# Start-up schedule of the first query/key projections: finer interleaving of x normalisation, transposes, hi/lo splits and the first four products across the scalar, tensor and vector engines

A Trainium2 kernel in raw Bass, reviewed for correctness before it was run.

## The reference

~~~python
import numpy as np
import jax
import jax.numpy as jnp
def _softmax(x, axis=-1):
    return jax.nn.softmax(x, axis=axis)
def _gelu(x):
    return jax.nn.gelu(x, approximate=True)
def _silu(x):
    return jax.nn.silu(x)
def _sigmoid(x):
    return jax.nn.sigmoid(x)
def _layernorm(x, axis=-1, eps=1e-05):
    m = jnp.mean(x, axis=axis, keepdims=True)
    v = jnp.var(x, axis=axis, keepdims=True)
    return (x - m) / jnp.sqrt(v + eps)
def _scatter_add(tgt, idx, src, axis=0):
    return tgt.at[idx].add(src)
def _segment_sum(src, seg, n):
    return jax.ops.segment_sum(src, seg, n)
kernel_name = 'mk_sandwich_d1_jaxref_r8_c21502'
def setup_inputs(seed: int=0):
    np.random.seed(seed)
    _w = jnp.asarray
    def _L0_attn_setup():
        import jax, jax.numpy as jnp
        import numpy as np
        Q_DIM = 512
        N_HEADS = 32
        HEAD_DIM = 128
        INNER = N_HEADS * HEAD_DIM
        EPS = 1e-06
        def rms_norm(x, w):
            xf = x.astype(jnp.float32)
            var = jnp.mean(xf * xf, axis=-1, keepdims=True)
            return (w.astype(jnp.float32) * xf * jax.lax.rsqrt(var + EPS)).astype(x.dtype)
        key = jax.random.key(seed)
        ks = jax.random.split(key, 12)
        s = 1.0 / np.sqrt(Q_DIM)
        return {'hidden_states': jax.random.normal(ks[0], (2, 256, Q_DIM), dtype=jnp.float32), 'Wq': jax.random.normal(ks[1], (Q_DIM, INNER), dtype=jnp.float32) * s, 'bq': jnp.zeros((INNER,), dtype=jnp.float32), 'Wk': jax.random.normal(ks[2], (Q_DIM, INNER), dtype=jnp.float32) * s, 'bk': jnp.zeros((INNER,), dtype=jnp.float32), 'Wv': jax.random.normal(ks[3], (Q_DIM, INNER), dtype=jnp.float32) * s, 'bv': jnp.zeros((INNER,), dtype=jnp.float32), 'Wo': jax.random.normal(ks[4], (INNER, Q_DIM), dtype=jnp.float32) * s, 'bo': jnp.zeros((Q_DIM,), dtype=jnp.float32), 'gq': jnp.ones((INNER,), dtype=jnp.float32), 'gk': jnp.ones((INNER,), dtype=jnp.float32)}
    _L0_attn_in = _L0_attn_setup()
    def _L0_ffn_setup():
        import jax, jax.numpy as jnp
        import numpy as np
        MAX_THRESHOLD = 1.0 / 8.0
        SCALING = 32.0 / 16.0
        key = jax.random.key(seed)
        ks = jax.random.split(key, 8)
        B_, S, D, O, E, R = (4, 256, 512, 512, 8, 16)
        sd = 1.0 / np.sqrt(D)
        return {'x': jax.random.normal(ks[0], (B_, S, D), jnp.float32), 'W_base': jax.random.normal(ks[1], (O, D), jnp.float32) * sd, 'b_base': jax.random.normal(ks[2], (O,), jnp.float32) * 0.01, 'W_gate': jax.random.normal(ks[3], (E, D), jnp.float32) * sd, 'W_thr': jax.random.normal(ks[4], (1, D), jnp.float32) * sd, 'b_thr': jax.random.normal(ks[5], (1,), jnp.float32) * 0.01, 'A': jax.random.normal(ks[6], (E, R, D), jnp.float32) * sd, 'B': jax.random.normal(ks[7], (O,), jnp.float32)[None, :, None] * jnp.zeros((E, O, R), jnp.float32) + jax.random.normal(jax.random.fold_in(key, 7), (E, O, R), jnp.float32) * (1.0 / np.sqrt(R))}
    _L0_ffn_in = _L0_ffn_setup()
    _d = {'L0_attn_hidden_states': _L0_attn_in['hidden_states'], 'L0_attn_Wq': _L0_attn_in['Wq'], 'L0_attn_bq': _L0_attn_in['bq'], 'L0_attn_Wk': _L0_attn_in['Wk'], 'L0_attn_bk': _L0_attn_in['bk'], 'L0_attn_Wv': _L0_attn_in['Wv'], 'L0_attn_bv': _L0_attn_in['bv'], 'L0_attn_Wo': _L0_attn_in['Wo'], 'L0_attn_bo': _L0_attn_in['bo'], 'L0_attn_gq': _L0_attn_in['gq'], 'L0_attn_gk': _L0_attn_in['gk'], 'L0_ffn_W_base': _L0_ffn_in['W_base'], 'L0_ffn_b_base': _L0_ffn_in['b_base'], 'L0_ffn_W_gate': _L0_ffn_in['W_gate'], 'L0_ffn_W_thr': _L0_ffn_in['W_thr'], 'L0_ffn_b_thr': _L0_ffn_in['b_thr'], 'L0_ffn_A': _L0_ffn_in['A'], 'L0_ffn_B': _L0_ffn_in['B']}
    _x0 = _d['L0_attn_hidden_states']
    _d['L0_attn_hidden_states'] = jax.random.normal(jax.random.fold_in(jax.random.key(seed), 1), (2, 512, 512), dtype=_x0.dtype)
    del _x0
    return _d
def reference(L0_attn_hidden_states, L0_attn_Wq, L0_attn_bq, L0_attn_Wk, L0_attn_bk, L0_attn_Wv, L0_attn_bv, L0_attn_Wo, L0_attn_bo, L0_attn_gq, L0_attn_gk, L0_ffn_W_base, L0_ffn_b_base, L0_ffn_W_gate, L0_ffn_W_thr, L0_ffn_b_thr, L0_ffn_A, L0_ffn_B):
    def _L0_attn_ref(hidden_states, Wq, bq, Wk, bk, Wv, bv, Wo, bo, gq, gk):
        import jax, jax.numpy as jnp
        import numpy as np
        Q_DIM = 512
        N_HEADS = 32
        HEAD_DIM = 128
        INNER = N_HEADS * HEAD_DIM
        EPS = 1e-06
        def rms_norm(x, w):
            xf = x.astype(jnp.float32)
            var = jnp.mean(xf * xf, axis=-1, keepdims=True)
            return (w.astype(jnp.float32) * xf * jax.lax.rsqrt(var + EPS)).astype(x.dtype)
        B, S, _ = hidden_states.shape
        q = hidden_states @ Wq + bq
        k = hidden_states @ Wk + bk
        v = hidden_states @ Wv + bv
        q = rms_norm(q, gq)
        k = rms_norm(k, gk)
        q = q.reshape(B, S, N_HEADS, HEAD_DIM).transpose(0, 2, 1, 3)
        k = k.reshape(B, S, N_HEADS, HEAD_DIM).transpose(0, 2, 1, 3)
        v = v.reshape(B, S, N_HEADS, HEAD_DIM).transpose(0, 2, 1, 3)
        scale = 1.0 / np.sqrt(HEAD_DIM)
        attn = jnp.einsum('bhqd,bhkd->bhqk', q.astype(jnp.float32), k.astype(jnp.float32)) * scale
        attn = jax.nn.softmax(attn, axis=-1)
        out = jnp.einsum('bhqk,bhkd->bhqd', attn, v.astype(jnp.float32))
        out = out.transpose(0, 2, 1, 3).reshape(B, S, INNER).astype(hidden_states.dtype)
        return out @ Wo + bo
    def _L0_ffn_ref(x, W_base, b_base, W_gate, W_thr, b_thr, A, B):
        import jax, jax.numpy as jnp
        import numpy as np
        MAX_THRESHOLD = 1.0 / 8.0
        SCALING = 32.0 / 16.0
        base = jnp.einsum('bsd,od->bso', x, W_base) + b_base
        D = x.shape[-1]
        xf = x.reshape(-1, D)
        gate_logits = jax.nn.softmax(xf @ W_gate.T, axis=-1)
        thresholds = jax.nn.sigmoid(xf @ W_thr.T + b_thr) * MAX_THRESHOLD
        adapted = gate_logits - thresholds
        selected = (adapted >= 0).astype(x.dtype)
        weights = adapted * selected
        wsum = jnp.sum(weights, axis=-1, keepdims=True)
        wsum = jnp.where(wsum == 0, jnp.ones_like(wsum), wsum)
        weights = weights / wsum
        h = jnp.einsum('nd,erd->ner', xf, A)
        moe = jnp.einsum('ner,ne,eor->no', h, weights, B) * SCALING
        out = base + moe.reshape(base.shape)
        return out
    x = L0_attn_hidden_states
    x = x + _layernorm(_L0_attn_ref(_layernorm(x, axis=-1), L0_attn_Wq, L0_attn_bq, L0_attn_Wk, L0_attn_bk, L0_attn_Wv, L0_attn_bv, L0_attn_Wo, L0_attn_bo, L0_attn_gq, L0_attn_gk), axis=-1)
    x = x + _layernorm(_L0_ffn_ref(_layernorm(x, axis=-1), L0_ffn_W_base, L0_ffn_b_base, L0_ffn_W_gate, L0_ffn_W_thr, L0_ffn_b_thr, L0_ffn_A, L0_ffn_B), axis=-1)
    return x
_drawn_inputs = setup_inputs
def setup_inputs(seed=0):
    import zlib
    import numpy as np
    out = dict(_drawn_inputs(seed))
    spreads = {'L0_attn_bq': (0.0, 0.1),
     'L0_attn_bk': (0.0, 0.8),
     'L0_attn_bv': (0.0, 0.1),
     'L0_attn_bo': (0.0, 0.1),
     'L0_attn_gq': (1.0, 0.2),
     'L0_attn_gk': (1.0, 0.2)}
    factors = {'L0_ffn_b_base': 8.0}
    for name, (base, spread) in spreads.items():
        noise = np.random.default_rng([zlib.crc32(name.encode()), seed]).standard_normal(out[name].shape)
        drawn = base * np.exp(spread * noise) if base else spread * noise
        out[name] = jnp.asarray(drawn.astype(out[name].dtype))
    for name, factor in factors.items():
        out[name] = (out[name] * factor).astype(out[name].dtype)
    return out
~~~

## The kernel before

This version passed the check below.

Parts that the change does not touch are left out, as marked.

~~~python
from contextlib import ExitStack
import concourse.bass as bass
from concourse import mybir
F32 = mybir.dt.float32
F32R = mybir.dt.float32r
F16 = mybir.dt.float16
ALU = mybir.AluOpType
ACT = mybir.ActivationFunctionType
AX = mybir.AxisListType
P = 128
def build(nc, x, w_qk, w_vo, tables, bo, w_base, w_in, b_t, b_base, b_thr, out):
    NT = x.shape[0]
    D = x.shape[2]
    C = D // P
    HEADS = w_qk.shape[0]
    INNER = HEADS * P
    PAIRS = HEADS // 2
    TB = NT // 2
    S = TB * P
    TOK = NT * P
    E = 8
    R = P // E
    IN = P + E + 1
    WIDE = 2 * P
    IN_STEP = w_in.shape[2]
    LN_EPS, RMS_EPS = 1e-5, 1e-6
    SCORE_SCALE = float(P) ** -0.5
    assert C == TB == 4 and S == 512
    BY_BATCH = [(par, g) for b in range(2) for par in range(2) for g in (2 * b, 2 * b + 1)]
    vo_top_scratch = nc.dram_tensor("vo_top_scratch", [2, P], F32, kind="Internal").ap()
    qk_top_scratch = nc.dram_tensor("qk_top_scratch", [HEADS, P, 2], F32, kind="Internal").ap()
    ffn_top_scratch = nc.dram_tensor("ffn_top_scratch", [1, P, 4], F32, kind="Internal").ap()
    q_k_scratch = nc.dram_tensor("q_k_scratch", [HEADS, 2, P, 2, S], F32, kind="Internal").ap()
    with ExitStack() as ctx:
        def sb(name, shape, dt=F32, stack=ctx):
            return stack.enter_context(nc.sbuf_tensor(name, shape, dt))
        def sem(name):
            return ctx.enter_context(nc.semaphore(name))
        ps = ctx.enter_context(nc.psum_tensor("ps", [P, 8, 512], F32))
        SCORE, YB, VB, OB = 0, 4, 6, 7
        X_UP, W_UP, QK_UP, P_UP = 2.0 ** 10, 2.0 ** 14, 2.0 ** 9, 2.0 ** 14
        V_DOWN = 2.0 ** 15 / (D * W_UP * X_UP)
        Q_DOWN = 2.0 ** 14 / (D * W_UP * X_UP)
        O_DOWN = 0.5 / P_UP
        H_DOWN = 2.0 ** 15 / (2 * D * W_UP * X_UP)
        B_UP = W_UP * X_UP * V_DOWN * 0.5 / W_UP
        LEAST = 1e-20
        X = (0, 1, 2, 3, 2, 3, 6, 7)
        SUMS = (5, 5, 7, 1)
        Z = ((4, 5, 6, 7), (7, 6, 7, 6))
        HIDDEN = (2, 2)
        BASE = ((0, 1, 4, 5), (7, 6, 0, 1))
        HW = (3, 4)
        LAST = (1, 2)
# ... lines 55 to 310 left out
        def _(sp):
# ... lines 312 to 345 left out
            def phase_a(i, o, weights=True, unit=3, more=None):
                h, par = 4 * i + o, o % 2
                if weights:
                    sp.wait_ge(wa_lo_ready, 2 * h + 4)
                    load_wa(h + 5, (o + 1) % 4)
                if unit:
# ... lines 352 to 355 left out
                store_qk(h, par, 1, 2 * h + 2)
            sp.wait_ge(wa_lo_ready, 2)
            load_wa(4, 0)
            sp.wait_ge(wa_lo_ready, 4)
            load_wa(5, 1)
            sp.wait_ge(x_turned, NT)
            sp.dma_start(y[:, NT - 1, :], bo).then_inc(y_set, 16)
            store_qk(0, 0, 0, 1)
            store_tops(4, 0)
            sp.wait_ge(wa_lo_ready, 6)
            load_wa(6, 2)
            load_tops(4, 0)
# ... lines 368 to 489 left out
        def _(pool):
# ... lines 491 to 548 left out
            with pool.Fori(1, PAIRS - 1) as i:
                phase_a(i)
            def add_squares(pos, done):
                par, g = BY_BATCH[pos]
                w, cols = g % 2, slice(g // 2 * S, (g // 2 + 1) * S)
                pool.wait_ge(acc_ready, done)
                pool.wait_ge(sq_ready, 8 * (PAIRS - 1) + pos + 1)
                pool.tensor_tensor(acc[:, w, cols], acc[:, w, cols], squares[:, par, w, cols],
                                   ALU.add).then_inc(acc_ready, 1)
# ... lines 558 to 571 left out
            ADDED = 4 * HEADS + 4
# ... lines 573 to 651 left out
                pool.wait_ge(y_shifted, t + 1)
                pool.wait_ge(ffn_normed, t + 1)
                pool.tensor_tensor(y[:, t, :], y[:, t, :], x_again(t), ALU.add).then_inc(out_ready[0], 1)
            ln_roots(1, 0, TB)
            ln_roots(2, 0, TB)
            ln_roots(1, TB, TB)
            ln_roots(2, TB, TB)
            ln_roots(3, 0, TB)
            add_ffn(2)
            add_ffn(3)
            ln_roots(3, TB, 1)
            ln_roots(3, TB + 1, 1)
            ln_roots(3, TB + 2, 1)
            add_ffn(TB + 1)
            add_ffn(TB + 2)
            ln_roots(3, NT - 1, 1)
        @block.scalar
        def _(act):
            def high_wa(h, slot):
                act.wait_ge(qk_up_ready, h + 1)
                for w in range(2):
                    act.activation(wa_hi[:, slot, w], wa_stage[:, slot, w], ACT.Copy,
                                   scale=qk_up[:, slot, w:w + 1]).then_inc(wa_hi_ready, 1)
            def norm_x(*tiles):
                for t in tiles:
                    act.wait_ge(nmr_ready, t // 2 + 1)
                    act.activation(y[:, t, :], y[:, t, :], ACT.Identity, bias=nmr[:, 0, t:t + 1],
                                   scale=rstd[:, 0, t:t + 1]).then_inc(x_normed[0], 1)
            def high_x(b):
                for t in range(TB * b, TB * b + TB):
                    act.wait_ge(x_turned, t + 1)
                    act.activation(xh[:, :, t * P:(t + 1) * P],
                                   ps[:, X[t], :].rearrange("p (c n) -> p c n", c=C), ACT.Copy,
                                   scale=X_UP).then_inc(xh_ready, 1)
            norm_x(0)
            norm_x(2)
            high_x(0)
            high_wa(0, 0)
            high_wa(1, 1)
            norm_x(4)
            norm_x(6)
            high_x(1)
            act.wait_ge(tab_loaded, 16)
            def bias_columns(h, par):
                act.activation(q_k_bias[:, par, :], tab[:, 0:2, bass.ds(h, 1)].rearrange(
                    "p w a -> p (w a)"), ACT.Copy, scale=X_UP).then_inc(bias_ready, 1)
            def square(par, g, slot, count):
                w, b = g % 2, g // 2
                act.wait_ge(qk_product, count)
                act.activation(squares[:, par, w, b * S:(b + 1) * S], ps[:, 4 * par + g, :],
                               ACT.Square, bias=q_k_bias[:, par, w:w + 1],
                               scale=qk_down[:, slot, w:w + 1]).then_inc(sq_ready, 1)
            def query(par, g, slot):
                b = g // 2
                act.activation(q_s[:, par, b * S:(b + 1) * S], ps[:, 4 * par + g, :], ACT.Identity,
                               bias=q_b[:, slot:slot + 1], scale=Q_DOWN).then_inc(q_s_ready, 1)
                act.activation(pair(qk_out[:, par, b, 1, :])[:, 0, :], ps[:, 4 * par + g, :], ACT.Identity,
                               bias=q_b[:, slot:slot + 1], scale=Q_DOWN).then_inc(q_hi_ready, 1)
            def item(par, g, slot, count):
                square(par, g, slot, count)
                if g % 2 == 0:
                    query(par, g, slot)
            bias_columns(0, 0)
            bias_columns(1, 1)
            act.wait_ge(bias_ready, 2)
            for pos, (par, g) in enumerate(BY_BATCH):
                if pos == 0 or pos == 2:
                    act.wait_ge(q_b_ready, par + 1)
                item(par, g, par, pos + 1)
                if pos == 3:
                    high_wa(2, 2)
                if pos == 5:
                    high_wa(3, 3)
            def store_tops(h, par):
# ... lines 726 to 736 left out
            def phase_a(i, o, tops=True, top=True):
# ... lines 738 to 743 left out
                for g in range(4):
# ... lines 745 to 750 left out
                    item(par, g, o % 4, 4 * h + g + 1)
                    if g == 0 and tops:
                        load_tops(h + 3, 1 - par)
                    if g == 1 and top:
                        store_tops(h + 4, par)
            def split_wv(pair, slot, c):
                act.activation(wv_hi[:, slot, c:c + 2, :], wv_stage[:, c:c + 2, :],
                               ACT.Copy, scale=v_up[:, :]).then_inc(wv_hi_ready, 1)
            def split_wo(pair, slot, h):
                act.activation(wo_hi[:, slot, h, :], wo_stage[:, h, :], ACT.Copy,
                               scale=o_up[:, :]).then_inc(wo_hi_ready, 1)
            with act.Fori(1, PAIRS // 2 - 1) as i:
                for o in range(-2, 2):
# ... lines 764 to 779 left out
            def evacuate_v(item, tile, bank):
                act.wait_ge(v_product, item)
                act.activation(vh[:, tile:tile + 2, :], ps[:, bank, :].rearrange("p (t n) -> p t n", t=2),
                               ACT.Copy, scale=V_DOWN).then_inc(vh_ready, 1)
            def high_k(s, m):
                act.wait_ge(qk_scaled, m + 1)
                act.activation(k_hi[:, s % 2, :], qk_in[:, s, 0, :], ACT.Copy).then_inc(qk_hi_ready, 1)
            def spread(b, bank):
                act.wait_ge(rms_spread, b + 1)
                act.activation(factors(b), ps[:, bank, :], ACT.Copy, scale=QK_UP).then_inc(rms_row_ready, 1)
            high_k(0, 0)
            spread(0, 4)
# ... lines 792 to 794 left out
            def evacuate_o(h, s, n):
                act.wait_ge(o_product, n + 1)
                act.sem_inc(o_begun, 1)
                act.activation(o_t[:, s % 2, :], ps[:, OB, :], ACT.Identity, bias=tab[:, 4, bass.ds(h, 1)],
                               scale=O_DOWN).then_inc(o_t_ready, 1)
            def last_high(h):
                bank = (OB, VB)[h]
# ... lines 802 to 804 left out
                act.activation(ps[:, bank, :], ps[:, bank, :], ACT.Identity,
                               bias=tab[:, 4, HEADS - 2 + h:HEADS - 1 + h], scale=O_DOWN).then_inc(last_scaled, 1)
                act.wait_ge(last_scaled, h + 1)
                act.activation(oth[:, h, S:2 * S], ps[:, bank, :], ACT.Copy).then_inc(last_high_ready, 1)
# ... lines 809 to 814 left out
            def exponentials(n, sl, i):
                act.wait_ge(max_ready, 4 * n + i + 1)
                act.activation(ps[:, SCORE + i, :], ps[:, SCORE + i, :], ACT.Exp, bias=neg_max[:, sl, i:i + 1],
                               scale=-1.0, accum_out=row_sum[:, sl, i:i + 1]).then_inc(exp_ready, 1)
            def high_halves(n, sl, i, first=False):
                if i == 0:
# ... lines 821 to 823 left out
                act.activation(pair_q[:, 0, i, :], ps[:, SCORE + i, :], ACT.Identity,
                               scale=row_inv[:, sl, i:i + 1]).then_inc(high_ready, 1)
            def output(p, s):
                evacuate_o(2 * p + s % 2 - (0 if s >= 2 else 2), (s - 2) % 4, 4 * p + s - 2)
# ... lines 828 to 909 left out
            def high_base(*chunks):
                def some():
                    act.wait_ge(ffn_by_ready, 1)
                    for c in chunks:
                        act.activation(wb_hi[:, c, :], wb_stage[:, c, :], ACT.Copy,
                                       scale=wb_up[:, :]).then_inc(ffn_hi_ready, 1)
                return some
            def high_others():
                act.activation(bt_hi[:, :], bt_stage[:, :], ACT.Copy, scale=bt_up[:, :]).then_inc(ffn_hi_ready, 1)
                act.activation(in_hi[:, :, 0:IN], in_stage[:, :, 0:IN], ACT.Copy,
                               scale=ffn_by[:, 1:2]).then_inc(ffn_hi_ready, 1)
            step(PAIRS - 1, 0, 1, high_base(0, 1))
            step(PAIRS - 1, 1, 1, high_base(2, 3))
# ... lines 923 to 929 left out
            def make_z(b):
                act.wait_ge(nmr_ready, 6 + 2 * b)
                for k in range(0, TB, 2):
# ... lines 933 to 935 left out
                    act.activation(z[:, k, :], y[:, t, :], ACT.Identity, bias=nmr[:, 2, t:t + 1],
                                   scale=rstd[:, 2, t:t + 1]).then_inc(z_ready[0], 1)
            def high_z(b, tiles):
                for t in (TB * b + k for k in tiles):
                    act.wait_ge(z_turned, t + 1)
                    act.activation(zh[:, :, t * P:(t + 1) * P],
                                   ps[:, Z[b][t % TB], :].rearrange("p (c n) -> p c n", c=C),
                                   ACT.Copy, scale=X_UP).then_inc(zh_ready, 1)
            def gate_exps(b):
                gb = slice(TB * b, TB * b + TB)
                act.wait_ge(gate_in, 2 * b + 1)
                act.activation(g_e[:, gb, :], g_e[:, gb, :], ACT.Exp, scale=ffn_by[:, 2:3]).then_inc(gate_exp, 1)
                act.wait_ge(gate_in, 2 * b + 2)
                act.activation(g_s[:, 1, gb], g_s[:, 0, gb], ACT.Exp, scale=-1.0).then_inc(gate_exp, 1)
            def high_hw(b):
                act.wait_ge(hw_turned, b + 1)
                act.activation(hw_hi[:, b, :], ps[:, HW[b], :], ACT.Copy, scale=H_DOWN).then_inc(hw_hi_ready, 1)
            def norm_ffn(t, count):
                act.wait_ge(nmr_ready, count)
                act.activation(x_again(t), x_again(t), ACT.Identity, bias=nmr[:, 3, t:t + 1],
                               scale=rstd[:, 3, t:t + 1]).then_inc(ffn_normed, 1)
            step(PAIRS - 1, 3, 1, nothing, value=False, prepare=False, between=high_others)
            for t in range(TB):
# ... lines 959 to 987 left out
        @block.tensor
        def _(pe):
            def three(outp, lhs, rhs, first, last):
                pe.matmul(outp, lhs[0], rhs[0], start=first, stop=False)
                pe.matmul(outp, lhs[0], rhs[1], start=False, stop=False)
                return pe.matmul(outp, lhs[1], rhs[0], start=False, stop=last)
            pe.wait_ge(const_ready, 5)
            def in_between(bank, count):
                for _ in range(count):
                    pe.matmul(ps[:, bank, :], oth[:, 0, 0:P], wo_hi[:, 1, 0, :], start=True, stop=True)
            def of_constants(bank, count):
                for _ in range(count):
                    pe.matmul(ps[:, bank, 0:2 * P], ident[:, :].bitcast(F16)[:, 0:P], ones[:, :].bitcast(F16),
                              start=True, stop=True)
            def largest_sums(h):
                pe.wait_ge(qk_top_ready, h + 1)
                pe.matmul(ps[:, SUMS[h], 2 * h:2 * h + 2], ones[:, :], qk_top[:, h % 2, :],
                          start=True, stop=True).then_inc(qk_top_summed, 1)
            def turn_tables():
                pe.wait_ge(gain_step, 1)
                pe.transpose(ps[0:HEADS, 6, 0:P], tab[:, 3, :], ident[:, :])
                pe.transpose(ps[0:HEADS, 6, P:2 * P], tab[:, 0, :], ident[:, :]).then_inc(gain_turned, 1)
            def spread_tops():
                pe.wait_ge(gain_step, 4)
                pe.matmul(ps[:, 7, 0:2 * HEADS], ones[0:HEADS, :],
                          gain_diag[0:HEADS, :, :].rearrange("p w h -> p (w h)"),
                          start=True, stop=True).then_inc(gains_spread, 1)
            def turn_x(b):
                for t in range(TB * b, TB * b + TB):
                    pe.wait_ge(x_normed[t % 2], t // 2 + 1)
                    for c in range(C):
                        ins = pe.transpose(ps[:, X[t], c * P:(c + 1) * P], y[:, t, c * P:(c + 1) * P], ident[:, :])
                    ins.then_inc(x_turned, 1)
            def q_or_k(par, g, slot):
                w, b = g % 2, g // 2
                cols = slice(b * S, (b + 1) * S)
                for c in range(C):
                    ins = three(ps[:, 4 * par + g, :], (wa_hi[:, slot, w, c], wa_lo[:, slot, w, c]),
                                (xh[:, c, cols], xl[:, c, cols]), c == 0, c == C - 1)
                ins.then_inc(qk_product, 1)
            of_constants(4, 24)
            turn_x(0)
            largest_sums(0)
            of_constants(4, 12)
            pe.wait_ge(xl_ready, TB)
            for pos, (par, g) in enumerate(BY_BATCH):
                if pos < 4:
                    pe.wait_ge(wa_lo_ready, pos + 1)
                if pos == 3:
                    pe.wait_ge(exp_scale_ready, 3)
                    turn_x(1)
                if pos == 4:
                    pe.wait_ge(xl_ready, NT)
                    largest_sums(2)
                if pos == 6:
                    pe.wait_ge(k_out_ready, 1)
                    largest_sums(3)
                if pos == 7:
                    pe.wait_ge(qk_down_ready, 6)
                q_or_k(par, g, par)
                if pos == 0:
                    largest_sums(1)
                    turn_tables()
                if pos == 1:
                    spread_tops()
            def phase_a(i, o):
                h, par = 4 * i + o, o % 2
                pe.wait_ge(wa_lo_ready, 2 * h + 1)
                pe.sem_inc(pe_begun, 1)
                pe.wait_ge(k_out_ready, 2 * h - 3)
                q_or_k(par, 0, o % 4)
                pe.wait_ge(wa_lo_ready, 2 * h + 2)
                q_or_k(par, 1, o % 4)
                pe.wait_ge(k_out_ready, 2 * h - 1)
                q_or_k(par, 2, o % 4)
                q_or_k(par, 3, o % 4)
            pe.wait_ge(qk_down_ready, 8)
            with pe.Fori(1, PAIRS // 2) as i:
                for o in range(-2, 2):
                    phase_a(i, o)
            def v_item(slot, tile, bank):
                for k in range(2):
                    cols = slice((tile + k) * P, (tile + k + 1) * P)
                    for c in range(C):
                        ins = three(ps[:, bank, 2 * P * k:2 * P * (k + 1)], (xh[:, c, cols], xl[:, c, cols]),
                                    (wv_hi[:, slot, c], wv_lo[:, slot, c]), c == 0, c == C - 1)
                ins.then_inc(v_product, 1)
            def column_sums(b, bank):
                for w in range(2):
                    for t in range(TB):
                        col = NT * b + TB * w + t
                        tok = slice((TB * b + t) * P, (TB * b + t + 1) * P)
                        ins = pe.matmul(ps[:, bank, col:col + 1], acc[:, w, tok], ones[:, 0:1],
                                        start=True, stop=True)
                ins.then_inc(col_sums, 1)
            def spread(b, bank):
                pe.wait_ge(rms_ready, b + 1)
                for k in range(TB):
                    col = NT * b + TB + k
                    ins = pe.matmul(ps[:, bank, k * P:(k + 1) * P], rms[:, col:col + 1].broadcast_to([P, P]),
                                    ident[:, :], start=True, stop=True)
                ins.then_inc(rms_spread, 1)
            for pos, (par, g) in enumerate(BY_BATCH):
                if pos == 0 or pos == 2:
                    pe.wait_ge(wa_lo_ready, 2 * (HEADS - 1 + par))
                if pos % 2 == 0:
                    pe.wait_ge(k_out_ready, 2 * (HEADS - 3 + par) - 1 + g // 2)
                if pos < 7:
                    q_or_k(par, g, 2 + par)
                if pos == 4:
                    pe.wait_ge(acc_ready, 4 * HEADS + 3)
                    column_sums(0, 0)
                if pos == 5:
                    spread(0, 4)
            pe.wait_ge(k_out_ready, 2 * HEADS - 1)
            pe.wait_ge(var_ready, 5)
            def y_item(slot, tile, bank):
                cols = slice(tile * P, (tile + 1) * P)
                for h in range(2):
                    ins = three(ps[:, bank, :], (oth[:, h, cols], otl[:, h, cols]),
                                (wo_hi[:, slot, h, :], wo_lo[:, slot, h, :]), h == 0, h == 1)
                ins.then_inc(y_product, 1)
            def scores(n, s, first=False):
                sl = s % 2
# ... lines 1112 to 1118 left out
            def attend(n, sl, b, bank=OB):
# ... lines 1120 to 1122 left out
                for k in range(TB):
                    ins = three(ps[:, bank, :], (vh[:, TB * b + k, d], vl[:, TB * b + k, d]),
                                (pair_k[:, sl, 0, :, k, :], pair_k[:, sl, 1, :, k, :]), k == 0, k == TB - 1)
                ins.then_inc(o_product, 1)
            def rows(p, s, par, n, wait=True):
                pair, slot = (p, par) if s == 3 else (p - 1, 1 - par)
# ... lines 1129 to 1189 left out
            N = 4 * PAIRS - 2
# ... lines 1191 to 1217 left out
            for k in range(TB):
                ins = pe.matmul(ps[:, VB, :], vh[:, TB + k, P:2 * P], pair_k[:, 1, 1, :, k, :],
                                start=False, stop=k == TB - 1)
            ins.then_inc(o_product, 1)
            def last_rows(h):
                for t in range(TB):
# ... lines 1224 to 1226 left out
                    if h == 1:
                        ins.then_inc(y_product, 1)
            pe.wait_ge(last_low_ready, 1)
            pe.wait_ge(y_added, 2 * N - 1)
# ... lines 1231 to 1233 left out
            in_between(OB, 6)
            def turn_z(b, tiles):
                for k in tiles:
                    pe.wait_ge(z_ready[k % 2], 2 * b + k // 2 + 1)
                    for c in range(C):
                        ins = pe.transpose(ps[:, Z[b][k], c * P:(c + 1) * P],
                                           z[:, k, c * P:(c + 1) * P], ident[:, :])
                    ins.then_inc(z_turned, 1)
            def hidden(b, tiles):
                for k in tiles:
                    t = TB * b + k
# ... lines 1245 to 1250 left out
                    if k == TB - 1:
                        ins.then_inc(hidden_ready, 1)
            def base(b, k, parts=range(C)):
                cols = slice((TB * b + k) * P, (TB * b + k + 1) * P)
# ... lines 1255 to 1257 left out
            def turn_hw(b):
                pe.wait_ge(hw_ready, b + 1)
                for k in range(TB):
                    ins = pe.transpose(ps[:, HW[b], k * P:(k + 1) * P], hw[:, b, k * P:(k + 1) * P], ident[:, :])
                ins.then_inc(hw_turned, 1)
            def experts(b, k):
                pe.wait_ge(hw_lo_ready, b + 1)
# ... lines 1265 to 1304 left out
        def _(dve):
            links, measured, roots = [0], [0], [0]
            def link(ins):
                links[0] += 1
                ins.then_inc(chain, 1)
                dve.wait_ge(chain, links[0])
            def y_tile(t):
# ... lines 1312 to 1314 left out
            def tile_moments(stage, t):
                measured[0] += 1
                dve.wait_ge(stats_ready, measured[0])
                dve.bn_aggr(mv[:, stage, t, :], stats[:, stage, t, :]).then_inc(mv_ready, 1)
            def moments(src, stage, tiles, before=None):
                for j, t in enumerate(tiles):
                    if before:
# ... lines 1322 to 1331 left out
            def wait_roots():
                roots[0] += 1
                dve.wait_ge(rstd_ready, roots[0])
            def offsets(stage, t, k):
                tiles = slice(t, t + k)
                wait_roots()
                dve.scalar_tensor_tensor(out=nmr[:, stage, tiles], in0=mv[:, stage, tiles, 0], scalar=-1.0,
                                         in1=rstd[:, stage, tiles], op0=ALU.mult,
                                         op1=ALU.mult).then_inc(nmr_ready, 1)
            def largest_qk(h, par, slot, count, first=False):
# ... lines 1342 to 1353 left out
            def inverses_up(h, par):
                dve.wait_ge(qk_down_ready, 2 * h + 2)
                dve.reciprocal(qk_up[:, par, :], qk_down[:, par, :]).then_inc(qk_up_ready, 1)
            def query_bias(h, par):
                dve.wait_ge(qk_up_ready, h + 1)
                dve.sem_inc(col_begun, 1)
                dve.tensor_scalar(q_b[:, par:par + 1], tab[:, 0, bass.ds(h, 1)], qk_up[:, par, 0:1], X_UP * Q_DOWN,
                                  ALU.mult, ALU.mult).then_inc(q_b_ready, 1)
            def key_columns(h, par):
# ... lines 1363 to 1365 left out
                                  ALU.mult).then_inc(k_cols_ready, 1)
                dve.tensor_scalar(exp_scale[:, bass.ds(h, 1)], exp_scale[:, bass.ds(h, 1)], qk_down[:, par, 0:1],
                                  None, ALU.mult).then_inc(k_cols_ready, 1)
            def first_factors(h):
                dve.wait_ge(qk_top_summed, h + 1)
                for w in range(2):
                    least = least_q[:, h:h + 1] if h >= 2 and w == 0 else LEAST
                    dve.tensor_scalar(qk_down[:, h, w:w + 1], ps[:, SUMS[h], 2 * h + w:2 * h + w + 1], least,
                                      1.0 / W_UP, ALU.max, ALU.mult).then_inc(qk_down_ready, 1)
                dve.sem_inc(qk_most_ready, 1)
                inverses_up(h, h)
                if h >= 2:
                    query_bias(h, h)
                    key_columns(h, h)
            def next_factors(h, par, slot):
                dve.wait_ge(qk_tops_loaded, 16 * (h - 3))
                dve.tensor_reduce(qk_most[:, slot, :], qk_tops[:, par].rearrange("p q w -> p w q"), AX.X,
                                  ALU.max).then_inc(qk_most_ready, 1)
                dve.wait_ge(qk_most_ready, h + 1)
                dve.sem_inc(col_begun, 1)
                dve.tensor_scalar(qk_down[:, slot, 0:1], qk_most[:, slot, 0:1], least_q[:, bass.ds(h, 1)], 1.0 / W_UP,
                                  ALU.max, ALU.mult).then_inc(qk_down_ready, 1)
                dve.tensor_scalar(qk_down[:, slot, 1:2], qk_most[:, slot, 1:2], LEAST, 1.0 / W_UP,
                                  ALU.max, ALU.mult).then_inc(qk_down_ready, 1)
                inverses_up(h, slot)
                query_bias(h, slot)
                key_columns(h, slot)
            def low_wa(h, slot):
                for w in range(2):
                    dve.wait_ge(wa_hi_ready, 2 * h + w + 1)
                    dve.scalar_tensor_tensor(out=wa_lo[:, slot, w], in0=wa_stage[:, slot, w],
                                             scalar=qk_up[:, slot, w:w + 1], in1=wa_hi[:, slot, w], op0=ALU.mult,
                                             op1=ALU.subtract).then_inc(wa_lo_ready, 1)
            def gain_products():
                dve.wait_ge(tab_loaded, 16)
                dve.tensor_tensor(tab[:, 3, :], tab[:, 2, :], tab[:, 3, :], ALU.mult).then_inc(gain_step, 1)
            def gain_tops():
                dve.wait_ge(gain_turned, 1)
                dve.tensor_reduce(gain_top[0:HEADS, :], ps[0:HEADS, 6, 0:2 * P].rearrange("p (w n) -> p w n", w=2),
                                  AX.X, ALU.max, apply_absolute_value=True).then_inc(gain_step, 1)
                dve.wait_ge(gain_step, 2)
                dve.wait_ge(const_ready, 5)
                for w in range(2):
                    dve.tensor_scalar(gain_diag[0:HEADS, w, :], ident[0:HEADS, 0:HEADS], gain_top[0:HEADS, w:w + 1],
                                      None, ALU.mult).then_inc(gain_step, 1)
            def read_tops():
                dve.wait_ge(gains_spread, 1)
                dve.tensor_scalar(exp_scale[:, :], ps[:, 7, 0:HEADS], LEAST,
                                  -SCORE_SCALE / (QK_UP * X_UP * Q_DOWN),
                                  ALU.max, ALU.mult).then_inc(exp_scale_ready, 1)
                dve.tensor_scalar(gain_down[:, :], ps[:, 7, 0:HEADS], LEAST, X_UP,
                                  ALU.max, ALU.mult).then_inc(exp_scale_ready, 1)
                dve.tensor_scalar(least_q[:, :], ps[:, 7, HEADS:2 * HEADS], 1.0 / D, LEAST,
                                  ALU.mult, ALU.max).then_inc(exp_scale_ready, 1)
            def scale_tables():
                dve.wait_ge(exp_scale_ready, 3)
                dve.reciprocal(gain_up[:, :], gain_down[:, :]).then_inc(gain_step, 1)
                dve.tensor_reduce(vo_top[:, 0:1], tab[:, 4, :], AX.X, ALU.max,
# ... lines 1424 to 1427 left out
                dve.wait_ge(gain_step, 7)
            def normed(t):
                dve.tensor_scalar(y[:, t, :], y[:, t, :], mv[:, 0, t, 0:1], rstd[:, 0, t:t + 1],
                                  ALU.subtract, ALU.mult).then_inc(x_normed[1], 1)
            def x_moments(t):
                moments(y_tile, 0, (t, t + 1), before=lambda t: dve.wait_ge(x_loaded[t], 16))
                variances(0, t, 2)
            def largest_of_first(w):
                dve.wait_ge(wa_loaded[0], 16)
                dve.tensor_reduce(qk_top[:, 0, w:w + 1], wa_stage[:, 0, w].rearrange("p c n -> p (c n)"), AX.X,
                                  ALU.max, apply_absolute_value=True).then_inc(qk_top_raw, 1)
            def low_x(tiles):
                for t in tiles:
                    dve.wait_ge(xh_ready, t + 1)
                    cols = slice(t * P, (t + 1) * P)
                    dve.scalar_tensor_tensor(out=xl[:, :, cols],
                                             in0=ps[:, X[t], :].rearrange("p (c n) -> p c n", c=C),
                                             scalar=X_UP, in1=xh[:, :, cols], op0=ALU.mult,
                                             op1=ALU.subtract).then_inc(xl_ready, 1)
            x_moments(0)
            dve.wait_ge(x_loaded[2], 16)
            tile_stats(y_tile, 0, 2)
            offsets(0, 0, 2)
            normed(1)
            dve.wait_ge(x_loaded[3], 16)
            tile_stats(y_tile, 0, 3)
            tile_moments(0, 2)
            tile_moments(0, 3)
            variances(0, 2, 2)
            largest_of_first(0)
            offsets(0, 2, 2)
            normed(3)
            largest_of_first(1)
            with_bias(0)
            low_x((0, 1, 2))
            first_factors(0)
            low_x((3,))
            low_wa(0, 0)
            query_bias(0, 0)
            gain_products()
            largest_qk(1, 1, 1, 16, first=True)
            with_bias(1)
            x_moments(4)
            first_factors(1)
            gain_tops()
            low_wa(1, 1)
            query_bias(1, 1)
            read_tops()
            x_moments(6)
            offsets(0, 4, 2)
            normed(5)
            offsets(0, 6, 2)
            normed(7)
            largest_qk(2, 0, 2, 16)
            low_x(range(TB, NT))
            scale_tables()
            key_columns(0, 0)
            key_columns(1, 1)
            def store_k(par, b, slot, count):
                dve.wait_ge(sq_ready, count)
                dve.tensor_scalar(qk_out[:, par, b, 0, :], ps[:, 4 * par + 2 * b + 1, :],
                                  k_b[:, slot:slot + 1], k_g[:, slot:slot + 1],
                                  ALU.add, ALU.mult).then_inc(k_out_ready, 1)
            def largest_of_unit(u, slot, count):
                dve.wait_ge(u_loaded[slot], count)
                dve.sem_inc(col_begun, 1)
                dve.tensor_reduce(vo_top[:, bass.ds(u + 1, 1)], u_stage[:, slot, :], AX.X, ALU.max,
                                  apply_absolute_value=True).then_inc(u_top_ready, 1)
            dve.wait_ge(k_cols_ready, 6)
            first_factors(2)
            largest_qk(3, 1, 3, 16)
            store_k(0, 0, 0, 2)
            largest_qk(4, 0, 0, 32)
            low_wa(2, 2)
            first_factors(3)
            store_k(1, 0, 1, 4)
            largest_qk(5, 1, 1, 32)
            store_k(0, 1, 0, 6)
            low_wa(3, 3)
            largest_of_unit(0, 0, 16)
            store_k(1, 1, 1, 8)
            largest_of_unit(1, 1, 16)
# ... lines 1510 to 1633 left out
            def mean(stage, t):
                dve.tensor_scalar(neg_mean[:, stage, t:t + 1], total[:, stage, t:t + 1], -1.0 / D, None,
                                  ALU.mult).then_inc(mean_ready, 1)
            def variances_left(stage, tiles, count):
                dve.wait_ge(left_ready, count)
                dve.tensor_scalar(var_eps[:, stage, tiles], left_sq[:, stage, tiles], 1.0 / D, LN_EPS, ALU.mult,
# ... lines 1640 to 1692 left out
            for i in range(TB):
                if i == TB - 1:
                    dve.wait_ge(qk_product, 8 * PAIRS)
                low_halves(0, 0, i, True)
            dve.wait_ge(stored[1][1], 16 * (PAIRS - 1))
# ... lines 1698 to 1843 left out
            N = 4 * PAIRS - 2
# ... lines 1845 to 1955 left out
def kernel(L0_attn_hidden_states, L0_attn_Wq, L0_attn_bq, L0_attn_Wk, L0_attn_bk, L0_attn_Wv, L0_attn_bv,
# ... lines 1957 to 1962 left out
    D, C = x.shape[-1], x.shape[-1] // P
# ... lines 1964 to 1992 left out
    aps = [nc.dram_tensor(name, a.shape, mybir.dt.from_np(a.dtype), kind="ExternalInput").ap()
           for name, a in arrays.items()]
    out = nc.dram_tensor("out", arrays["x"].shape, F32, kind="ExternalOutput").ap()
# ... lines 1996 to 1999 left out
~~~

## The change

The change shortens the start of the kernel by letting the tensor engine begin the first projections before every operand half exists. A new `part` helper issues the hi·hi, hi·lo and lo·hi passes of one product separately, each behind only the semaphore it needs. The transposes and high halves of x are cut into single tiles, and the normalisation of tile 5 moves from the vector engine to the scalar engine. The vector engine's queue is reordered so that scale factors, low halves and moments come out in the order the tensor engine consumes them.

~~~diff
--- before.py
+++ after.py
@@ -675,23 +675,25 @@
             def norm_x(*tiles):
                 for t in tiles:
                     act.wait_ge(nmr_ready, t // 2 + 1)
                     act.activation(y[:, t, :], y[:, t, :], ACT.Identity, bias=nmr[:, 0, t:t + 1],
-                                   scale=rstd[:, 0, t:t + 1]).then_inc(x_normed[0], 1)
-            def high_x(b):
-                for t in range(TB * b, TB * b + TB):
+                                   scale=rstd[:, 0, t:t + 1]).then_inc(x_normed[t % 2], 1)
+            def high_x(*tiles):
+                for t in tiles:
                     act.wait_ge(x_turned, t + 1)
                     act.activation(xh[:, :, t * P:(t + 1) * P],
                                    ps[:, X[t], :].rearrange("p (c n) -> p c n", c=C), ACT.Copy,
                                    scale=X_UP).then_inc(xh_ready, 1)
             norm_x(0)
+            high_x(0, 1)
             norm_x(2)
-            high_x(0)
+            high_x(2, 3)
             high_wa(0, 0)
             high_wa(1, 1)
-            norm_x(4)
+            norm_x(4, 5)
+            high_x(4)
             norm_x(6)
-            high_x(1)
+            high_x(5, 6, 7)
             act.wait_ge(tab_loaded, 16)
             def bias_columns(h, par):
                 act.activation(q_k_bias[:, par, :], tab[:, 0:2, bass.ds(h, 1)].rearrange(
                     "p w a -> p (w a)"), ACT.Copy, scale=X_UP).then_inc(bias_ready, 1)
@@ -1011,10 +1013,10 @@
                 pe.wait_ge(gain_step, 4)
                 pe.matmul(ps[:, 7, 0:2 * HEADS], ones[0:HEADS, :],
                           gain_diag[0:HEADS, :, :].rearrange("p w h -> p (w h)"),
                           start=True, stop=True).then_inc(gains_spread, 1)
-            def turn_x(b):
-                for t in range(TB * b, TB * b + TB):
+            def turn_x(*tiles):
+                for t in tiles:
                     pe.wait_ge(x_normed[t % 2], t // 2 + 1)
                     for c in range(C):
                         ins = pe.transpose(ps[:, X[t], c * P:(c + 1) * P], y[:, t, c * P:(c + 1) * P], ident[:, :])
                     ins.then_inc(x_turned, 1)
@@ -1024,33 +1026,60 @@
                 for c in range(C):
                     ins = three(ps[:, 4 * par + g, :], (wa_hi[:, slot, w, c], wa_lo[:, slot, w, c]),
                                 (xh[:, c, cols], xl[:, c, cols]), c == 0, c == C - 1)
                 ins.then_inc(qk_product, 1)
+            def part(par, g, part_of_w, part_of_x):
+                w = g % 2
+                for c in range(C):
+                    ins = pe.matmul(ps[:, 4 * par + g, :], part_of_w[:, par, w, c], part_of_x[:, c, 0:S],
+                                    start=part_of_w is wa_hi and part_of_x is xh and c == 0,
+                                    stop=part_of_w is wa_lo and c == C - 1)
+                return ins
             of_constants(4, 24)
-            turn_x(0)
+            turn_x(0, 1, 2, 3)
             largest_sums(0)
             of_constants(4, 12)
+            pe.wait_ge(xh_ready, TB)
+            pe.wait_ge(xl_ready, 1)
+            pe.wait_ge(wa_hi_ready, 1)
+            part(0, 0, wa_hi, xh)
             pe.wait_ge(xl_ready, TB)
+            part(0, 0, wa_hi, xl)
+            pe.wait_ge(wa_lo_ready, 1)
+            part(0, 0, wa_lo, xh).then_inc(qk_product, 1)
+            pe.wait_ge(wa_hi_ready, 2)
+            part(0, 1, wa_hi, xh)
+            largest_sums(1)
+            turn_tables()
+            part(0, 1, wa_hi, xl)
+            pe.wait_ge(wa_lo_ready, 2)
+            part(0, 1, wa_lo, xh).then_inc(qk_product, 1)
+            pe.wait_ge(wa_hi_ready, 3)
+            part(1, 0, wa_hi, xh)
+            part(1, 0, wa_hi, xl)
+            pe.wait_ge(wa_lo_ready, 3)
+            part(1, 0, wa_lo, xh).then_inc(qk_product, 1)
+            spread_tops()
+            turn_x(4, 5)
+            pe.wait_ge(wa_hi_ready, 4)
+            part(1, 1, wa_hi, xh)
+            part(1, 1, wa_hi, xl)
+            pe.wait_ge(exp_scale_ready, 3)
+            turn_x(6, 7)
+            pe.wait_ge(wa_lo_ready, 4)
+            part(1, 1, wa_lo, xh).then_inc(qk_product, 1)
+            pe.wait_ge(xl_ready, NT)
             for pos, (par, g) in enumerate(BY_BATCH):
                 if pos < 4:
-                    pe.wait_ge(wa_lo_ready, pos + 1)
-                if pos == 3:
-                    pe.wait_ge(exp_scale_ready, 3)
-                    turn_x(1)
-                if pos == 4:
-                    pe.wait_ge(xl_ready, NT)
+                    continue
+                if pos == 5:
                     largest_sums(2)
                 if pos == 6:
                     pe.wait_ge(k_out_ready, 1)
                     largest_sums(3)
                 if pos == 7:
                     pe.wait_ge(qk_down_ready, 6)
                 q_or_k(par, g, par)
-                if pos == 0:
-                    largest_sums(1)
-                    turn_tables()
-                if pos == 1:
-                    spread_tops()
             def phase_a(i, o):
                 h, par = 4 * i + o, o % 2
                 pe.wait_ge(wa_lo_ready, 2 * h + 1)
                 pe.sem_inc(pe_begun, 1)
@@ -1389,10 +1418,10 @@
                                   ALU.max, ALU.mult).then_inc(qk_down_ready, 1)
                 inverses_up(h, slot)
                 query_bias(h, slot)
                 key_columns(h, slot)
-            def low_wa(h, slot):
-                for w in range(2):
+            def low_wa(h, slot, blocks=(0, 1)):
+                for w in blocks:
                     dve.wait_ge(wa_hi_ready, 2 * h + w + 1)
                     dve.scalar_tensor_tensor(out=wa_lo[:, slot, w], in0=wa_stage[:, slot, w],
                                              scalar=qk_up[:, slot, w:w + 1], in1=wa_hi[:, slot, w], op0=ALU.mult,
                                              op1=ALU.subtract).then_inc(wa_lo_ready, 1)
@@ -1458,29 +1487,30 @@
             offsets(0, 2, 2)
             normed(3)
             largest_of_first(1)
             with_bias(0)
-            low_x((0, 1, 2))
+            low_x((0,))
             first_factors(0)
-            low_x((3,))
-            low_wa(0, 0)
-            query_bias(0, 0)
+            low_x((1, 2, 3))
+            low_wa(0, 0, (0,))
             gain_products()
             largest_qk(1, 1, 1, 16, first=True)
             with_bias(1)
+            low_wa(0, 0, (1,))
+            query_bias(0, 0)
+            first_factors(1)
             x_moments(4)
-            first_factors(1)
+            low_wa(1, 1, (0,))
             gain_tops()
-            low_wa(1, 1)
-            query_bias(1, 1)
+            offsets(0, 4, 2)
+            x_moments(6)
             read_tops()
-            x_moments(6)
-            offsets(0, 4, 2)
-            normed(5)
+            low_wa(1, 1, (1,))
             offsets(0, 6, 2)
             normed(7)
+            query_bias(1, 1)
+            low_x(range(TB, NT))
             largest_qk(2, 0, 2, 16)
-            low_x(range(TB, NT))
             scale_tables()
             key_columns(0, 0)
             key_columns(1, 1)
             def store_k(par, b, slot, count):
~~~

## The check

The check is the build for the chip, then a run in the instruction-level simulator with its race detector on. The run must end, and the outputs must be finite and agree with the reference within bounds. The ways it can end:

A. it passes
B. a data race: two accesses to the same memory (SBUF, PSUM or DRAM) that nothing orders, a PSUM bank conflict among them
C. a semaphore race: a wait that different increments can meet, or an increment or clear that is not ordered with a wait and can change what the wait sees
D. deadlock or hang: instructions wait on each other for ever, whether the build finds the cycle, the simulator stops, or the run times out
E. NaN or inf turns up in an output or on the way
F. wrong values: finite, but they differ from the reference by more than the check allows
G. a read of memory that was never written or still holds another tile's data, or an access out of bounds
H. the build refuses the kernel: no space, an operand or instruction that the hardware rules do not allow, or a check of the builder such as low-precision accumulation
I. the chip stops the program with an error

## The review, before the run

**PSUM banks (safe).**
- Bank 0 is overwritten by `part(0, 0, wa_hi, xh)` only after `xh_ready >= 4` and `xl_ready >= 1`, so both readers of tile 0 are done.
- Banks 1, 2 and 3 are reused after `xl_ready >= TB`.
- Bank 5 holds the sums for heads 0 and 1. `part(1, 1, ...)` follows `wa_hi_ready >= 3`. That comes from `high_wa(1, 1)`, which waited for `qk_up_ready` 2, after `first_factors(1)` read the bank.
- Bank 6 is read by `gain_tops` before `gain_step` reaches 4, and `spread_tops` waits for that.
- Bank 7 is read three times in `read_tops`, and PE waits for `exp_scale_ready` 3 before `turn_x(6, 7)`.
- `largest_sums(2)` enters bank 7 after `xl_ready >= NT`, and pos 7 still waits for `qk_down_ready` 6.

**Accumulation (safe).** Each `part` group starts once, on `wa_hi`/`xh` with c = 0, and stops on `wa_lo` with c = 3. That is the same twelve products in another order. What runs between the passes of an open group goes to other banks.

**Deadlock (none found).**
- `high_wa(1, 1)` needs `first_factors(1)`, which needs `largest_sums(1)`. PE reaches that after `wa_lo_ready` 1 and `wa_hi_ready` 2, both available earlier.
- `high_x(4)` needs `x_turned` 5, and PE reaches `turn_x(4, 5)` after `wa_lo_ready` 3 and `gain_step` 4. `norm_x(4, 5)` waits for `nmr_ready` 3.
- `norm_x(6)` needs `nmr_ready` 4, given after `low_wa(1, 1, (1,))`, which needs only `wa_hi_ready` 4.
- `wa_lo_ready`, `nmr_ready` and `rstd_ready` keep their counts and order.

**`x_normed[1]` (least trust).** Before the change each of the two semaphores had one producer: ACT raised `x_normed[0]` for even tiles and DVE raised `x_normed[1]` for odd ones. PE's `pe.wait_ge(x_normed[t % 2], t // 2 + 1)` is sound because increments on one engine's compute instructions, as these are, arrive in program order.

Now `norm_x(4, 5)` with `.then_inc(x_normed[t % 2], 1)` makes ACT raise `x_normed[1]` for tile 5. DVE still raises it for tiles 1, 3 and 7. The waits are 1, 2, 3 and 4 for tiles 1, 3, 5 and 7.

Increments 1 and 2 are safely first. ACT waits for `nmr_ready` 3, which DVE raises after `normed(3)`. The third increment is meant to be ACT's tile 5, but it could also be DVE's `normed(7)`. Something must therefore make `normed(7)` wait for ACT's tile 5.

DVE's waits between `offsets(0, 4, 2)` and `normed(7)` are:
- `x_moments(6)`: the loads of tiles 6 and 7, plus DVE's own statistics.
- `read_tops()`: `gains_spread` 1, which PE gives before `turn_x(4, 5)`.
- `low_wa(1, 1, (1,))`: `wa_hi_ready` 4, which ACT gives before `norm_x(4, 5)`.
- `offsets(0, 6, 2)`: the fourth `rstd_ready`, from the root computation on variances that DVE produced. Part of the producer's code is not shown, but nothing there should depend on tile 5.

None of these follows ACT's write of `y[:, 5, :]`. With ACT delayed, the increments of tiles 1, 3 and 7 make 3. PE's wait for tile 5 would then pass while ACT is still normalising that tile in place. PE's wait on `x_normed[0]` for tile 4 does not help, since ACT does tile 5 after tile 4.

In the usual timing ACT finishes tile 5 well before DVE reaches `normed(7)`, so the values would probably be right. The ordering is still not established. A race detector that checks which increments can satisfy a wait should reject it. The same gap could instead be reported as a data race on `y[:, 5, :]`.

A repair is a separate semaphore for tile 5, or a DVE wait on ACT's tile 5 before `normed(7)`.

**Shapes and numerics (safe).** `part` uses slot `par` and columns `0:S`, matching `q_or_k` for batch 0. ACT's `x*rstd + nmr` equals DVE's subtract-and-multiply up to rounding. `nmr_ready` 3 covers tiles 4 and 5.

Chances: A 0.12, B 0.10, C 0.72, D 0.02, E 0.01, F 0.01, G 0.01, H 0.01, I 0.00.

Forecast: C.

## The result

The version failed with a semaphore race.

~~~text
SemaphoreRace: DVE (I-5707) increments semaphore 117:x_normed1 from 3 to 4 and is not ordered after PE (I-2871)'s wait for it >= 3, which can be met by Activation (I-1367) (incremented it to 3) and also by this update: on hardware the wait may pass after either.
~~~

## The repair

A later version passed the same check. Against the failing version:

~~~diff
--- before.py
+++ after.py
@@ -670,19 +670,19 @@
             def high_wa(h, slot):
                 act.wait_ge(qk_up_ready, h + 1)
                 for w in range(2):
                     act.activation(wa_hi[:, slot, w], wa_stage[:, slot, w], ACT.Copy,
                                    scale=qk_up[:, slot, w:w + 1]).then_inc(wa_hi_ready, 1)
             def norm_x(*tiles):
                 for t in tiles:
                     act.wait_ge(nmr_ready, t // 2 + 1)
                     act.activation(y[:, t, :], y[:, t, :], ACT.Identity, bias=nmr[:, 0, t:t + 1],
-                                   scale=rstd[:, 0, t:t + 1]).then_inc(x_normed[t % 2], 1)
+                                   scale=rstd[:, 0, t:t + 1]).then_inc(x_normed[0], 1)
             def high_x(*tiles):
                 for t in tiles:
                     act.wait_ge(x_turned, t + 1)
                     act.activation(xh[:, :, t * P:(t + 1) * P],
                                    ps[:, X[t], :].rearrange("p (c n) -> p c n", c=C), ACT.Copy,
                                    scale=X_UP).then_inc(xh_ready, 1)
             norm_x(0)
             high_x(0, 1)
             norm_x(2)
@@ -1008,21 +1008,23 @@
             def turn_tables():
                 pe.wait_ge(gain_step, 1)
                 pe.transpose(ps[0:HEADS, 6, 0:P], tab[:, 3, :], ident[:, :])
                 pe.transpose(ps[0:HEADS, 6, P:2 * P], tab[:, 0, :], ident[:, :]).then_inc(gain_turned, 1)
             def spread_tops():
                 pe.wait_ge(gain_step, 4)
                 pe.matmul(ps[:, 7, 0:2 * HEADS], ones[0:HEADS, :],
                           gain_diag[0:HEADS, :, :].rearrange("p w h -> p (w h)"),
                           start=True, stop=True).then_inc(gains_spread, 1)
+            normed_by = ((0, 1), (1, 1), (0, 2), (1, 2), (0, 3), (0, 4), (0, 5), (1, 3))
             def turn_x(*tiles):
                 for t in tiles:
-                    pe.wait_ge(x_normed[t % 2], t // 2 + 1)
+                    by, count = normed_by[t]
+                    pe.wait_ge(x_normed[by], count)
                     for c in range(C):
                         ins = pe.transpose(ps[:, X[t], c * P:(c + 1) * P], y[:, t, c * P:(c + 1) * P], ident[:, :])
                     ins.then_inc(x_turned, 1)
             def q_or_k(par, g, slot):
                 w, b = g % 2, g // 2
                 cols = slice(b * S, (b + 1) * S)
                 for c in range(C):
                     ins = three(ps[:, 4 * par + g, :], (wa_hi[:, slot, w, c], wa_lo[:, slot, w, c]),
                                 (xh[:, c, cols], xl[:, c, cols]), c == 0, c == C - 1)
~~~

## Which parts matter

Each of these was run through the same check:

- only the part of the repair at lines 679 to 679 (from `scale=rstd[:, 0, t:t + 1]).then_inc(x_normed[t % 2], 1)`) of the failing version: failed with a data race ("RaceCondition: Single-core race (core 0) / READ(y) without proper synchronization with prior op WRITE(y) which is Activation instruction #12, but this READ is only synchronized with Activation instructions through #11. / Prior Instruction I-1367 : ACT Activation wait:S[nmr_ready]>=3 out=[dt.float32@y_set+2560:[[4096, 128], [1, 512]]] in=[dt.float32@y_set+2560:[[4096, 128], [1, 512]], dt.float32@nmr_set+5:[[32, 128], [1, 1]], dt.float32@rstd_set+5:[[32, 128], [1, 1]], 0] func=ActivationFunctionType.Identity  update:S[x_normed0]++1")
- only the part of the repair at lines 1017 to 1019 (from `def turn_x(*tiles):`) of the failing version: deadlocked ("DeadlockException: Deadlock detected! / simulate(): machine quiescent with 57 timeline(s) still parked — deadlock: /   core 0 I-1375: parked on SemWait { wait: SyncWait { sync_type: semaphore, id: 118, ant_name: Some("x_turned"), wait_mode: sem_ge_imm, wait_value: Some(7), wait_reg: None }, receive_overhead_ns: 8 }")

## Why

**The fault.** Three lines meet on `x_normed[1]`. `norm_x(4, 5)` puts tile 5 on ACT. The changed tail `.then_inc(x_normed[t % 2], 1)` makes ACT raise `x_normed[1]` for it. DVE still raises the same semaphore in `normed(t)` for tiles 1, 3 and 7. PE reads it through `pe.wait_ge(x_normed[t % 2], t // 2 + 1)`.

PE's waits on `x_normed[1]` are 1, 2, 3 and 4 for tiles 1, 3, 5 and 7. The intended order of increments is DVE tile 1, DVE tile 3, ACT tile 5, DVE tile 7. The first two are fixed: `norm_x(4, 5)` waits for `nmr_ready` 3, and DVE raises that in `offsets(0, 4, 2)`, after `normed(3)`.

The last two are not fixed. Between `offsets(0, 4, 2)` and `normed(7)`, no DVE wait that is printed follows ACT's tile 5. `gains_spread` comes from PE before `turn_x(4, 5)`. `wa_hi_ready` 4 comes from ACT before `norm_x(4, 5)`. So either increment may be the third, and PE's wait for 3 does not prove that tile 5 is normalised.

**The message.** It states exactly this. In the simulated run ACT (I-1367) brought the value to 3 and DVE (I-5707) took it from 3 to 4. DVE's update is not ordered after PE's wait for 3, so it could have met that wait too. A later message shows I-1367 writing `y_set+2560`. With 512 elements per tile that is tile 5, and its bias `nmr_set+5` agrees.

**The repair.** It has two parts, and the runs show that neither suffices alone.

- `.then_inc(x_normed[0], 1)` gives each semaphore one producer again. ACT raises `x_normed[0]` for tiles 0, 2, 4, 5, 6, and DVE raises `x_normed[1]` for tiles 1, 3, 7.
- `normed_by` moves the waits to match: tile 5 waits for ACT's fourth increment, tile 6 for its fifth, tile 7 for DVE's third.

With only the first part, PE still waits for `x_normed[1] >= 3` at tile 5, and the third increment is now DVE's tile 7. PE reads tile 5 ordered only behind ACT instruction #11. Counting ACT's activations from `norm_x(0)` gives one, two, one, two, four for the two `high_wa` calls, then tile 4 as #11 and tile 5 as #12. Here tile 7's increment, not tile 5's, meets the wait. It also shows that `normed(7)` can run while carrying no order after ACT's tile 5, the roots left out above included. Tile 7's wait for 4 could not have been met either, but the race was reported first.

With only the second part, ACT raises `x_normed[0]` for tiles 0, 2, 4 and 6, four times in all. PE's tile 5 passes at 4. Its next wait, for 5 at tile 6, has no increment left to meet it: on ACT `norm_x(6)` stands before `high_x(5, 6, 7)` and has already run. PE stops with `x_turned` at 6. ACT, later in its own order, then stops at the wait for 7, which is `t + 1` for tile 6 in `high_x`. PE is short of a count, and ACT waits for PE.

Together the parts cure the fault rather than silence the check: the wait for tile 5 can now be met only by the increment on tile 5's own write. The `part` helper, the split `high_x` and the DVE reordering of low halves are unchanged in the repair, so none of them needed changing to pass.

**Not settled.** How wide the timing margin is between ACT's tile 5 and `normed(7)` is not shown. Whether the check would accept a shared semaphore with a DVE wait on ACT's tile 5 was not run.

## On a chip

It could do harm: if DVE finished tile 7 before ACT finished tile 5, PE could transpose `y[:, 5, :]` before or during its normalisation, and wrong values would then enter the products. This rests on the tool's own words, on the code, and on the Trainium skill's "Trainium Architecture — The Big Picture", which says that the engines run in parallel and synchronise only through semaphores. No run shows a chip's timing taking that order; in the simulated run ACT came first.

## The review in hindsight

The review named the fault and its letter. The deciding step was to list the producers of `x_normed[1]` by engine and then ask what holds back the last one: "Something must therefore make `normed(7)` wait for ACT's tile 5." It went through DVE's waits one by one and found that none is ordered after ACT's write. The one link it could not read, the producer of `rstd_ready`, it marked as an expectation. The run with only the ACT line repaired bears that out, because PE's read was ordered only through ACT instruction #11, which is tile 4.

Its remark that the tile 4 wait does not help is confirmed by the same message. Its remark that the gap could appear as a data race on `y[:, 5, :]` matches that partial run, though the full version was stopped on the semaphore first.

One loose end is the second proposed repair, "a DVE wait on ACT's tile 5 before `normed(7)`". The message asks for order against PE's wait, and this form was not run. The repair that passed reused ACT's own semaphore with new counts, which is close in kind to the first proposal.

## What to carry to other kernels

When work on one tile moves from one engine to another, list for every semaphore involved which engine makes each increment, and in what order. A counted wait short of the full total shows that a particular event has happened only if no other increment can fill its place in the count; two engines raising one semaphore can break that, so check what orders each increment. Change the increment and the waits together: here the producer's half alone gave a data race, and the waiter's half alone left a wait with no increment to meet it.
